# A change to a kernel

A Trainium2 kernel in Tile. Each change is traced through the code before it is run; then its result is given, and at the end why.

## The inputs

From the reference program:

~~~python
kernel_name = 'mk_xattn_ffn_d1_seqx_r4_61b588'
~~~

The reference program's inputs, by name, type and shape:

~~~text
x: float32 [4, 1024, 256]
ctx_1024: float32 [4, 77, 256]
fside_Bx16_0: float32 [4, 16]
L0_xattn_ln1_w: float32 [256]
L0_xattn_ln1_b: float32 [256]
L0_xattn_ln2_w: float32 [256]
L0_xattn_ln2_b: float32 [256]
L0_xattn_Wq: float32 [256, 1024]
L0_xattn_Wkv: float32 [256, 2048]
L0_xattn_Wout: float32 [1024, 256]
L0_ffn_Wr: float32 [256, 9]
L0_ffn_Wg: float32 [9, 256, 704]
L0_ffn_Wu: float32 [9, 256, 704]
L0_ffn_Wd: float32 [9, 704, 256]
~~~

## The kernel

This version passes the check below. Parts that the changes do not touch are left out, as marked.

~~~python
from contextlib import ExitStack
import concourse.bass as bass
import concourse.tile as tile
from concourse import mybir
from concourse.masks import make_identity
from concourse._compat import with_exitstack
F32 = mybir.dt.float32
I32 = mybir.dt.int32
U32 = mybir.dt.uint32
AF = mybir.ActivationFunctionType
ALU = mybir.AluOpType
AX = mybir.AxisListType
P = 128
# ... lines 14 to 34 left out
):
    nc = tc.nc
    B, N, D = x.shape
    J = ctx_in.shape[1]
    H = fside.shape[1]
    INNER = wq.shape[1]
    DH = INNER // H
    E, _, FF = wg.shape
    C = D // P
    NP = H // 2
    TOK = B * N
    TB = 512
    NS = TB // P
    NG = TOK // TB
    GPB = N // TB
    NF = FF // P
    FT = FF - NF * P
    HJ = H * J
    JA = 64
    JR = J - JA
    NR = 2
    HR = H // NR
    KC = NP + NR
    W = 16
    N2 = NP // 2
    NA = KC * P
    DE = D + E
    HB = TB // J
    banks = [(h, min(HB, H - h)) for h in range(0, H, HB)]
    assert banks[-1][1] * J + E <= TB
    assert N2 == 4
    assert FT == 64 and DH == 64 and C == 2 and JR <= W and H * W == NR * P and B * W == JA
# ... lines 67 to 70 left out
    FLEX = (E + 1) // 2
    NONE = (HMAX - 4 * NPAIR) // 2 - FLEX
    RARE = 1
    ROWS = E * TOK + (NONE + 1) * P
    G_EARLY = NG - 4
    EARLY = 6
    assert E * (2 * P - 1) + 2 * P * (EARLY - 1) < 2 * G_EARLY * TB
    x_v = x.flatten_outer_dims().rearrange("(g p s) d -> g p s d", p=P, s=NS)
    out_r = out.flatten_outer_dims()
    out_v = out_r.rearrange("(g p s) d -> g p s d", p=P, s=NS)
    ctx.enter_context(tc.manual_schedule())
# ... lines 82 to 87 stand in the diff
    eps_t = const.tile([P, 1], F32, name="eps_t")
    nc.vector.memset(eps_t, EPS)
    ones = const.tile([P, P], F32, name="ones")
    nc.vector.memset(ones, 1.0)
    seen = const.tile([P, E], F32, name="seen")
    nc.vector.memset(seen, 0.0)
    tab = ctx.enter_context(tc.tile_pool(name="tab", bufs=1))
    ps_mm = ctx.enter_context(tc.tile_pool(name="ps_mm", bufs=5, space=bass.MemoryType.PSUM))
    ps_sc = ctx.enter_context(tc.tile_pool(name="ps_sc", bufs=1, space=bass.MemoryType.PSUM))
    assert len(banks) == 3
    stat = ctx.enter_context(tc.tile_pool(name="stat", bufs=4))
    halves = [ExitStack() for _ in range(2)]
    ctx.enter_context(halves[1])
    attention = ctx.enter_context(ExitStack())
    BH = B // 2
    def mm_tile(name):
        return ps_mm.tile([P, TB], F32, tag="mm", name=name)
    turn_of = [0]
    def bank_tile(name):
        turn_of[0] = (turn_of[0] + 1) % 8
        if turn_of[0] < 5:
            return mm_tile(name)
        k = turn_of[0] - 5
        return ps_sc.tile([P, TB], F32, tag=f"sc{k}", name=name)
    def evict(k, dst, src):
        if k % 2:
            nc.vector.tensor_copy(dst, src)
        else:
            nc.scalar.copy(dst, src)
    g_half, u_half = {}, {}
    for i in (1, 0):
        apool = halves[i].enter_context(tc.tile_pool(name=f"apool{i}", bufs=1))
        g_half[i] = apool.tile([P, BH, C, HJ + E], F32, name=f"g{i}")
        u_half[i] = apool.tile([P, BH, KC, DE], F32, name=f"u{i}")
    g_sb = [g_half[b // BH][:, b % BH] for b in range(B)]
    u_sb = [u_half[b // BH][:, b % BH] for b in range(B)]
# ... lines 124 to 126 left out
    def warm(ks):
        for k in ks:
            nc.tensor.matmul(
                bank_tile(f"warm{k}")[:, :D], idle[:, :P], idle, start=True, stop=True
# ... lines 131 to 137 left out
    def moments(src, n, name):
        k = src.shape[1]
        st = stat.tile([P, k, 6], F32, tag="bn", name=f"bn_{name}")
        mv = stat.tile([P, k, 2], F32, tag="mv", name=f"mv_{name}")
        for i in range(k):
            nc.vector.bn_stats(st[:n, i, :], src[:n, i, :])
        for i in range(k):
            nc.vector.bn_aggr(mv[:n, i, :], st[:n, i, :])
        return mv
    pools = {}
    zs, an_of = [], []
    def open_attention():
        for name, bufs in (("xpool", 3), ("qpool", 2), ("rpool", 2)):
# ... lines 151 to 157 stand in the diff
            nc.gpsimd.memset(an[:, H * JA :], 0.0)
    xg = {}
    def load_x(g):
        xg[g] = pools["xpool"].tile([P, NS, D], F32, tag="x", name=f"x{g}")
        nc.sync.dma_start(out=xg[g], in_=x_v[g])
    zscale, zstats = {}, {}
    def query_stats(g, s):
        if g not in zstats:
            zstats[g] = stat.tile([P, NS, 6], F32, tag="bnq", name=f"bn_q{g}", bufs=2)
        return nc.vector.bn_stats(zstats[g][:, s, :], xg[g][:, s, :])
    def query_variance(g):
        st = zstats.pop(g)
        mv = stat.tile([P, NS, 2], F32, tag="mvq", name=f"mv_q{g}", bufs=2)
        for s in range(NS):
            nc.vector.bn_aggr(mv[:, s, :], st[:, s, :])
        var = stat.tile([P, NS], F32, tag="qvar", name=f"qvar{g}")
        nc.vector.tensor_scalar(var, mv[:, :, 1], 1.0 + EPS, EPS * EPS, ALU.mult, ALU.add)
        zscale[g] = [mv, var]
    def query_root(g):
        sd = stat.tile([P, NS], F32, tag="qsd", name=f"qsd{g}")
        nc.scalar.activation(sd, zscale[g][1], AF.Sqrt)
        zscale[g].append(sd)
    def query_scale(g):
        mv, _, sd = zscale[g]
# ... lines 182 to 188 stand in the diff
        nc.vector.tensor_scalar(
            zs[i % 2][:, : D - 1], xg[g][:, s, : D - 1], mv[:, s, 0:1], r[:, s : s + 1],
            ALU.subtract, ALU.mult,
        )
    def query_turn(i):
        z = zs[i % 2]
        pz = mm_tile(f"pz{i}")
        for c in range(C):
            nc.tensor.transpose(pz[:, c * P : (c + 1) * P], z[:, c * P : (c + 1) * P], ident)
        zT = zTs[i] = pools["qpool"].tile([P, C, P], F32, tag="zT", name=f"zT{i}")
        nc.scalar.copy(zT.rearrange("p c t -> p (c t)"), pz[:, : C * P])
    def scores(i, k):
        zT = zTs[i]
        h, n = banks[k]
        if k == 0:
            nmx[i] = stat.tile([P, H], F32, tag="mx", name=f"mx{i}")
        psc = pscs[k] = ps_sc.tile([P, TB], F32, tag=f"sc{k}", name=f"psc{i}_{k}")
        w = n * J + (E if h + n == H else 0)
        for c in range(C):
            nc.tensor.matmul(
                psc[:, :w], zT[:, c, :], g_sb[i // NS // GPB][:, c, h * J : h * J + w],
                start=(c == 0), stop=(c == C - 1),
            )
        nc.vector.tensor_reduce(
            nmx[i][:, h : h + n], psc[:, : n * J].rearrange("p (h j) -> p h j", h=n), AX.X,
            ALU.max, negate=True,
        )
    def exponentials(i, k):
# ... lines 217 to 226 stand in the diff
        if s == 0:
            lgs[g] = pools["rpool"].tile([P, NS, E], F32, tag="lg", name=f"lg{g}")
        n = banks[-1][1] * J
        nc.scalar.activation(
            lgs[g][:, s, :], pscs[len(banks) - 1][:, n : n + E], AF.Copy,
# ... lines 232 to 243 stand in the diff
        )
        nc.vector.tensor_tensor(
# ... lines 246 to 275 stand in the diff
        po = pos.pop(i)
        nc.vector.tensor_tensor(xg[g][:, s, :], po[:, :D], xg[g][:, s, :], ALU.add)
        nc.vector.tensor_tensor(lgs[g][:, s, :], po[:, D:DE], lgs[g][:, s, :], ALU.add)
    def residual_stats(i):
        g, s = divmod(i, NS)
        if s == 0:
            fstats[g] = stat.tile([P, NS, 6], F32, tag="bnf", name=f"bn_f{g}", bufs=2)
        nc.vector.bn_stats(fstats[g][:, s, :], xg[g][:, s, :])
    vsides = ExitStack()
    vside = vsides.enter_context(tc.tile_pool(name="vside", bufs=1))
    with ExitStack() as kvs:
        kside = kvs.enter_context(tc.tile_pool(name="kside", bufs=1))
# ... lines 288 to 300 left out
        wo_sb = vside.tile([P, NP, DE], F32, name="wo_sb")
# ... lines 302 to 304 left out
        for i in range(2):
            at = slice(i * BH, (i + 1) * BH)
            nc.sync.dma_start(out=cx[:J, at], in_=ctx_in[at].rearrange("b j d -> j b d"))
# ... lines 308 to 318 left out
        fill = kside.tile([P, ROWS * 2 // P], I32, name="fill")
        nc.gpsimd.memset(fill, NOWHERE)
        nc.gpsimd.dma_start(out=list_d.rearrange("(p n) t -> p (n t)", p=P), in_=fill)
# ... lines 322 to 330 left out
        nc.scalar.activation(csd[:J], cmv[:J, :, 1], AF.Sqrt, bias=eps_t[:J])
# ... lines 332 to 334 left out
        pc = bank_tile("pc")
        for c in range(C):
            nc.tensor.transpose(
                pc[:, 2 * c : 2 * c + 2], crows[:, c * P : (c + 1) * P], ident[:2, :2]
# ... lines 339 to 369 left out
        for b in range(B):
# ... lines 371 to 375 left out
            else:
                nc.scalar.activation(
                    cn[:J, b, :], cx[:J, b, :], AF.Identity,
                    bias=cm[:J, b : b + 1], scale=cr[:J, b : b + 1],
# ... lines 380 to 384 left out
        for c in range(C):
# ... lines 386 to 395 left out
            else:
                nc.scalar.activation(
                    cT[:, c, :], pt[:, : B * J], AF.Identity,
                    bias=cwb[:, c, 1:2], scale=cwb[:, c, 0:1],
# ... lines 400 to 498 left out
        before = const.tile([P, P], F32, name="before")
# ... lines 500 to 532 left out
        for n in range(NP):
# ... lines 534 to 539 left out
            for c in range(C):
                for t in range(2):
# ... lines 542 to 549 left out
                    at = slice(h * J, (h + 1) * J)
# ... lines 551 to 579 left out
        def turn_wo(k, c):
            pt = bank_tile(f"pwo{k}_{c}")
            for q in range(TB // P):
                nc.tensor.transpose(
                    pt[:, q * P : (q + 1) * P], wo_sb[:, k + q, c * P : (c + 1) * P], ident
                )
            evict(c, woT[:, c, k * P : k * P + TB], pt)
        def wo_logits():
            pl = bank_tile("pwl")
            for c in range(C):
                for i in range(2):
                    nc.tensor.matmul(
                        pl[i * WC : (i + 1) * WC, :], wc_all[:, c, :],
                        woT[:, c, i * TB : (i + 1) * TB], start=(c == 0), stop=(c == C - 1),
                    )
            nc.scalar.copy(wl, pl[: 2 * WC, :])
        def turn_logits():
            pt = bank_tile("pwlt")
            for q in range(QB):
                nc.tensor.transpose(
                    pt[:, q * 2 * WC : (q + 1) * 2 * WC], wl[:, q * P : (q + 1) * P],
                    ident[: 2 * WC, : 2 * WC],
                )
            nc.vector.tensor_copy(
                wo_sb[:, :, D:].rearrange("p (i q) e -> p i q e", i=2),
                pt[:, : QB * 2 * WC].rearrange("p (q i e) -> p i q e", q=QB, i=2)[:, :, :, :E],
            )
        def context_values(k):
            n = k // 2 + k % 2 * N2
            pv = bank_tile(f"pv{n}")
            for c in range(C):
                nc.tensor.matmul(
                    pv[:, : B * J], wv_sb[:, c, n * P : (n + 1) * P], cT[:, c, :],
                    start=(c == 0), stop=(c == C - 1),
                )
            src = pv[:, : B * J].rearrange("p (b j) -> p b j", b=B)
            evict(k, vals[:, n], src[:, :, 0:JA])
            evict(k, vrem[:, n, :, :JR], src[:, :, JA:J])
        def quarters_of(n, name, left, new):
            pus = [new(f"{name}_{t}") for t in range(2)]
            for k in range(2):
                for t, pu in enumerate(pus):
                    half = slice(64 * t, 64 * t + 64)
                    nc.tensor.matmul(
                        pu[64 * k : 64 * k + 64, :DE], left(n + k * N2)[half],
# ... lines 625 to 627 left out
        def first_keys(b, n, new):
            pus = quarters_of(n, f"pu{b}_{n}", lambda m: vals[:, m, b, :], new)
            for t, pu in enumerate(pus):
                evict(t, u_sb[b][:, 2 * n + t, :], pu[:, :DE])
        def other_keys(n):
            pus = quarters_of(
                n, f"pur{n}", lambda m: vrem[:, m].rearrange("p b w -> p (b w)"), bank_tile
            )
            for t, pu in enumerate(pus):
                evict(t, urem[:, 2 * n + t, :], pu[:, :DE])
        def other_keys_placed(b):
            for k in range(2):
                for q in range(2 * N2 // NR):
                    at = (2 * q + k) * W
                    nc.sync.dma_start(
                        out=u_sb[b][at : at + JR, NP:, :],
                        in_=urem[64 * k + b * W : 64 * k + b * W + JR].rearrange(
# ... lines 645 to 693 stand in the diff
            tc.add_manual_dep(
                i.ins, other.ins.name,
                mybir.DependencyInfo(mybir.DependencyClass.Sync, mybir.DependencyReason.DATA),
                reason=reason,
            )
    PRODUCT = "product"
    wide = [P, NS, E]
    routed = {}
    def small(g, name, shape=(P, NS), dt=F32):
        return pools["rpool"].tile(list(shape), dt, tag=f"r_{name}", name=f"r_{name}{g}")
    def over(t):
        return t.unsqueeze(2).to_broadcast(wide)
    def residual(g):
        nc.sync.dma_start(out=out_v[g], in_=xg[g])
        mv = stat.tile([P, NS, 2], F32, tag="mvf", name=f"mv_f{g}", bufs=2)
        st = fstats.pop(g)
# ... lines 710 to 712 left out
    def root(g):
        sd = routed[g]["sd"] = small(g, "sd")
        nc.scalar.activation(sd, routed[g]["mv"][:, :, 1], AF.Sqrt, bias=eps_t)
    def logits(g):
# ... lines 717 to 719 left out
        lg = lgs.pop(g)
# ... lines 721 to 723 left out
        yield v.tensor_reduce(mx, lg, AX.X, ALU.max)
# ... lines 725 to 727 left out
    def normalised(g):
        y = pools["rpool"].tile([P, NS, D], F32, tag="y", name=f"y{g}", bufs=1)
# ... lines 730 to 736 left out
    def choices(g):
        v = nc.vector
        pb = routed[g]["pb"]
        sm, rs = small(g, "sm"), small(g, "rs")
        yield v.tensor_reduce(sm, pb, AX.X, ALU.add)
        yield v.reciprocal(rs, sm)
        yield v.tensor_tensor(pb, pb, over(rs), ALU.mult)
        m, o = [small(g, "m0"), small(g, "m1")], [small(g, "o0", wide), small(g, "o1", wide)]
        rest, top = small(g, "rest", wide), small(g, "top")
        for k, left in enumerate((pb, rest)):
            if k:
                yield v.scalar_tensor_tensor(rest, o[0], -2.0, pb, ALU.mult, ALU.add)
            yield v.tensor_reduce(m[k], left, AX.X, ALU.max)
            yield v.tensor_tensor(o[k], left, over(m[k]), ALU.is_equal)
            yield v.tensor_tensor(o[k], o[k], rank, ALU.mult)
            yield v.tensor_reduce(top, o[k], AX.X, ALU.max)
            yield v.tensor_tensor(o[k], o[k], over(top), ALU.is_equal)
        both, rb = small(g, "both"), small(g, "rb")
        yield v.tensor_tensor(both, m[0], m[1], ALU.add)
        yield v.reciprocal(rb, both)
        sel = small(g, "sel", wide)
        yield v.tensor_tensor(sel, o[0], o[1], ALU.add)
# ... lines 759 to 772 left out
    def ranks(g):
        pp = routed[g]["pp"] = mm_tile(f"pp{g}")
        sel, cums = routed[g]["sel"], routed[g]["cums"]
        nc.tensor.matmul(
            pp[:, : NS * E], before, sel.rearrange("p s e -> p (s e)"), start=True, stop=False
        )
        nc.tensor.matmul(
            pp[:, : NS * E], ones, cums.rearrange("p s e -> p (s e)"), start=False, stop=True
        )
    def places(g):
        v = nc.vector
        o, pp, entries = (routed[g][k] for k in ("o", "pp", "entries"))
        at = small(g, "at", wide)
        yield v.tensor_tensor(
            at, pp[:, : NS * E].rearrange("p (s e) -> p s e", s=NS), base, ALU.add
        )
        for k in range(2):
            yield v.tensor_tensor(o[k], o[k], at, ALU.mult)
            place, place_i = small(g, f"pl{k}"), small(g, f"pli{k}", (P, NS), I32)
            yield v.tensor_reduce(place, o[k], AX.X, ALU.add)
            yield v.tensor_copy(place_i, place)
            for s in range(NS):
                i = nc.gpsimd.indirect_dma_start(
                    out=list_d[:, :],
                    out_offset=bass.IndirectOffsetOnAxis(ap=place_i[:, s : s + 1], axis=0),
                    in_=entries[k].bitcast(I32)[:, s, :], in_offset=None,
                    bounds_check=E * TOK - 1, oob_is_err=False,
                )
                for other in sent:
                    tc.declare_no_dep(i.ins, other.ins, reason="other places of the lists")
                sent.append(i)
# ... lines 804 to 811 left out
    tabs = {}
    def place(name, src, n, step, size, shift=None, halves=False):
# ... lines 814 to 841 left out
        at = tab.tile([P, n], F32, name=f"{name}_at")
# ... lines 843 to 852 left out
        if halves:
            two = at.rearrange("p (m h) -> p m h", h=2)
            n //= 2
            at = tab.tile([P, n], F32, name=f"{name}_both")
# ... lines 857 to 860 left out
        tabs[name] = (ei, ai)
# ... lines 862 to 868 left out
    def early_blocks():
        v = nc.vector
        yield from count_of("early")
        full = row("full")
        ends = steps.rearrange(by_pair, t=4)[:, :, 1:, 0]
        begun = tab.tile(list(ends.shape), F32, name="early_begun")
        yield v.tensor_tensor(
            begun, ends, tabs["early_count"].unsqueeze(2).to_broadcast(list(ends.shape)), ALU.is_le
        )
        yield v.tensor_reduce(full, begun, AX.X, ALU.add)
        yield from place("early", full, EARLY, P, TOK // 2)
        yield from within("early", full, EARLY, taken)
    def late_blocks():
        v = nc.vector
        yield from count_of("late")
        rows = {n: row(n) for n in ("pairs", "used", "units", "alone", "halves")}
        pairs, used, units, alone, half = rows.values()
        begun = steps
        yield v.tensor_tensor(
            begun, steps, tabs["late_count"].unsqueeze(2).to_broadcast([P, E, NU]), ALU.is_lt
        )
        yield v.tensor_reduce(pairs, begun.rearrange(by_pair, t=4)[:, :, :, 3], AX.X, ALU.add)
        yield v.tensor_tensor(pairs, pairs, taken, ALU.subtract)
        yield from place("pair", pairs, NPAIR - EARLY, P, TOK // 2, taken)
        yield from within("pair", pairs, NPAIR - EARLY, used)
        yield v.tensor_tensor(used, used, taken, ALU.add)
        yield v.tensor_scalar(used, used, 2.0, None, ALU.mult)
        yield v.tensor_reduce(units, begun.rearrange(by_unit, t=2)[:, :, :, 1], AX.X, ALU.add)
        yield v.tensor_tensor(units, units, used, ALU.subtract)
        yield from place("one", units, NONE, P, TOK, used)
        yield from within("one", units, NONE, alone)
        yield v.tensor_tensor(used, used, alone, ALU.add)
        yield v.tensor_scalar(used, used, 2.0, None, ALU.mult)
        yield v.tensor_reduce(half, begun, AX.X, ALU.add)
        yield v.tensor_tensor(half, half, used, ALU.subtract)
        yield from place("flex", half, 2 * FLEX, U, TOK, used, halves=True)
        total = tab.tile([P, 1], I32, name="flex_total")
        yield v.tensor_copy(total, tabs["flex_ends"][:, E - 1 : E])
        tabs["flex_total"] = total
    LEAD = 2
    NB_W, NB_Y = LEAD + 2, LEAD + 1
    TS = 2 * P
# ... lines 911 to 913 left out
    blocks = [(2, i, "early") for i in range(EARLY)]
    made = {"one": 0, "flex": 0}
    for i in range(NPAIR - EARLY):
        blocks.append((2, i, "pair"))
        if i < NPAIR - EARLY - LAST_PAIRS:
            kind = "flex" if i % 3 == 1 and made["flex"] < FLEX - RARE else "one"
            blocks.append((1, made[kind], kind))
            made[kind] += 1
    assert made == {"one": NONE, "flex": FLEX - RARE} and RARE == 1 and LAST_PAIRS > 3
    NBLK = len(blocks)
    blocks.append((1, FLEX - RARE, "flex"))
    lists = {1: list_d[:, :], 2: list_d.rearrange("(r h) t -> r (h t)", h=2)}
    wgus, downs, xTs, cos = {}, {}, {}, {}
    hids, wds, yins, ids = [], [], [], []
    late = {}
    def of(tiles, j):
        return tiles[j % len(tiles)] if j < NBLK else late[id(tiles)]
    def open_late():
        attention.close()
        pool = ctx.enter_context(tc.tile_pool(name="late", bufs=1, side="right"))
        for key, shape, name in (
            ("w2", [P, C, 2 * FF], "w2"), ("d2", [P, NF + 1, D], "d2"),
# ... lines 936 to 939 left out
        ):
            late[key] = pool.tile(shape, F32, name=name)
        for t in (late["d2"], late[id(wds)]):
            nc.gpsimd.memset(t[0:64, NF, :], 0.0)
        for key in (id(yins), "co"):
            nc.gpsimd.memset(late[key], 0.0)
    def open_experts():
        for name, bufs in (("wpool", LEAD + 1), ("fpool", 1), ("spool", 2)):
            pools[name] = ctx.enter_context(tc.tile_pool(name=name, bufs=bufs))
        f = pools["fpool"]
        hids.extend(f.tile([P, NF + 1, TS], F32, name=f"hid{i}") for i in range(2))
        wds.extend(f.tile([P, NF + 1, D], F32, name=f"wd{i}") for i in range(NB_W))
        yins.extend(f.tile([P, 2, D], F32, name=f"yin{i}") for i in range(NB_Y))
        ids.extend(f.tile([P, b[0], 2], I32, name=f"ids{j}") for j, b in enumerate(blocks))
        for t in hids + wds:
# ... lines 955 to 961 stand in the diff
        )
        two = kind == "flex"
# ... lines 964 to 982 stand in the diff
        )
# ... lines 984 to 989 stand in the diff
            out=dst, out_offset=None, in_=src,
            in_offset=bass.IndirectOffsetOnAxis(ap=offsets, axis=0), **kw,
        )
    def tokens(j):
        nh, i, kind = blocks[j]
        got = gather(
            ids[j].rearrange("p h t -> p (h t)"), lists[nh], tabs[kind][1][:, i : i + 1]
        )
        if j in (0, EARLY):
            after(got, sent, "all places of the lists")
    def inputs(j):
        for h in range(blocks[j][0]):
            bound = TOK if j >= EARLY else G_EARLY * TB
            gather(of(yins, j)[:, h, :], y_d[:bound, :], ids[j][:, h, 0:1], bound)
    def turned_tile(j):
        xT = xTs[j] = late["xT"] if j >= NBLK else pools["spool"].tile(
# ... lines 1006 to 1012 stand in the diff
            for q in range(0, P, Q):
                yield nc.vector.transpose(
                    xT[q : q + Q].rearrange("p c (h t) -> p h c t", t=P)[:, :nh, :, a : a + Q],
                    of(yins, j)[a : a + Q].rearrange("p h (c d) -> p h c d", d=P)[
                        :, :nh, :, q : q + Q
                    ],
                )
    def turn(j):
        nh, xT = blocks[j][0], turned_tile(j)
        px = ps_sc.tile([P, TB], F32, tag="sc0", name=f"px{j}").rearrange("p (c t) -> p c t", c=C)
        for c in range(C):
            for h in range(nh):
                nc.tensor.transpose(
                    px[:, c, h * P : (h + 1) * P], of(yins, j)[:, h, c * P : (c + 1) * P], ident
                )
        nc.scalar.copy(xT[:, :, : nh * P], px[:, :, : nh * P])
    UP = [FF + FB + f * P for f in range(FA // P)] + [FF + FT + f * P for f in range(NF - FA // P)]
    def hidden_pair(j, also={}, upcoming=iter(())):
        (w,), xT, hid = wgus.pop(j), xTs.pop(j), hids[j % 2]
        for f in range(NF + 1):
            pg = mm_tile(f"pg{j}_{f}").rearrange("p (g t) -> p g t", g=2)
            for g, at in enumerate((f * P, UP[f]) if f < NF else (f * P,)):
                for c in range(C):
                    nc.tensor.matmul(
                        pg[:, g, :], w[:, c, at : at + P], xT[:, c, :],
                        start=(c == 0), stop=(c == C - 1),
                    )
            sl = pools["spool"].tile([P, TS], F32, tag="sl", name=f"sl{j}_{f}")
            if f < NF:
                nc.scalar.activation(sl, pg[:, 0, :], AF.Silu)
                nc.vector.tensor_tensor(hid[:, f, :], pg[:, 1, :], sl, ALU.mult)
            else:
                nc.scalar.activation(sl[64:128, :], pg[0:64, 0, :], AF.Silu)
                nc.vector.tensor_tensor(
                    hid[64:128, NF, :], pg[64:128, 0, :], sl[64:128, :], ALU.mult
                )
            pump()
            if f > 1:
                advance(upcoming, 4)
            for fn in also.get(f, ()):
                fn()
# ... lines 1054 to 1057 left out
    def hidden_one(j, upcoming=iter(())):
        ws, xT = wgus.pop(j), xTs.pop(j)
        hs = hss[j] = late["hs"] if j >= NBLK else pools["spool"].tile(
            [P, FF], F32, tag="hs", name=f"hs{j}", bufs=1
        )
        pgs = {}
        for k, (at, n) in (("g", (0, FA)), ("u", (FF + FB, FA)), ("b", (FA, 2 * FB))):
            pgs[k] = mm_tile(f"ps{k}{j}")
            for c in range(C):
                for w, rows in zip(ws, lanes(ws)):
                    nc.tensor.matmul(
                        pgs[k][rows, :n], xT[:, c, rows], w[:, c, at : at + n],
# ... lines 1070 to 1072 left out
        advance(upcoming, 8)
# ... lines 1074 to 1081 left out
    def hidden_turn(j):
        hs, hid = hss.pop(j), of(hids, j)
        for k in range(0, NF + 1, 3):
            ph = mm_tile(f"ph{j}_{k}")
            for q in range(3):
                at = min((k + q) * P, FF - P)
                nc.tensor.transpose(ph[:, q * P : (q + 1) * P], hs[:, at : at + P], ident)
# ... lines 1089 to 1091 left out
            else:
                nc.scalar.copy(hid[:, k : k + 3, :P], src)
    def down(j):
        ds, hid, nh = downs.pop(j), of(hids, j), blocks[j][0]
        co = cos[j] = late["co"] if j >= NBLK else pools["spool"].tile(
            [P, 2, D], F32, tag="co", name=f"co{j}", bufs=3
        )
        for h in range(nh):
            po = down_tile(j, h)
            for f in range(NF + 1):
                for d, rows in zip(ds, lanes(ds)):
                    at = slice(h * P + rows.start, h * P + rows.stop)
                    nc.tensor.matmul(
                        po[rows, :D], hid[:, f, at], d[:, f, :], start=(f == 0), stop=(f == NF)
                    )
            nc.vector.tensor_scalar(
                co[:, h, :], po[:, :D], ids[j].bitcast(F32)[:, h, 1:2], None, ALU.mult
            )
    def down_tile(j, h):
        po_next[0] = 3 - po_next[0]
        return ps_sc.tile([P, TB], F32, tag=f"sc{po_next[0]}", name=f"po{j}_{h}")
    def split(j):
        if blocks[j][2] != "flex":
            return
        alone[j] = pools["fpool"].tile([P, 2], I32, name=f"alone{j}")
        for h, off in enumerate((nowhere[1], nowhere[0])):
            nc.vector.tensor_scalar(alone[j][:, h : h + 1], ids[j][:, 0, 0:1], off, None, ALU.add)
# ... lines 1119 to 1124 left out
    def adding(j, rows):
        sent = []
        for h in range(blocks[j][0]):
            i = nc.gpsimd.indirect_dma_start(
                out=out_r, out_offset=bass.IndirectOffsetOnAxis(ap=rows_of(j, h, rows), axis=0),
                in_=cos[j][:, h, :], in_offset=None, bounds_check=TOK - 1, oob_is_err=False,
                compute_op=ALU.add,
# ... lines 1132 to 1134 left out
            sent.append(i)
    STEP, HOLD = 6, 3
    rest, held = [], [0]
    def pump():
# ... lines 1139 to 1141 left out
        for _ in range(STEP if rest else 0):
            got = next(rest[0], None)
            if got is None:
                rest.pop(0)
                if not rest:
                    fetch()
                return
            if got is PRODUCT:
# ... lines 1150 to 1156 stand in the diff
            ("inputs", inputs, LEAD), ("tokens", tokens, LEAD + 2),
        ):
            if name == "inputs":
                while ahead["tokens"] < min(now[0] + LEAD + 1, end):
# ... lines 1161 to 1167 stand in the diff
    def late_ready():
        return "flex_total" in tabs
    def advance(what, n=None):
        for _ in range(n) if n is not None else iter(int, 1):
            if next(what, None) is None:
                return True
        return False
    def routing(g):
        yield from residual(g)
        root(g)
        yield from logits(g)
        exponential(g)
        yield from normalised(g)
        yield from choices(g)
        yield from listed(g)
    def listed(g):
        yield PRODUCT
# ... lines 1185 to 1244 stand in the diff
                advance(residual(q))
                root(q)
            if g + 1 < NG:
                query_root(g + 1)
# ... lines 1249 to 1257 stand in the diff
                advance(normalised(q))
            if g + 2 < NG:
                load_x(g + 2)
        if early is not None:
# ... lines 1262 to 1283 stand in the diff
    for j in range(LAST):
        now[0] = j
        if j == EARLY:
            assert not rest
            open_late()
        fetch()
        if j == EARLY + 1:
            count = nc.values_load(
                tabs["flex_total"][0:1, 0:1], min_val=0, max_val=2 * FLEX
            )
        if j == RARE_AT - 1:
            tokens(NBLK)
            inputs(NBLK)
        if j == RARE_AT:
            weights(NBLK)
# ... lines 1299 to 1305 stand in the diff
            turn(j + 1)
        advance(upcoming)
        if j:
            split(j + 1)
            down(j - 1)
            for r in rounds_of(j - 1):
                adding(*r)
        if blocks[j][0] == 1:
            hidden_turn(j)
        if j == RARE_AT:
            split(NBLK)
            with tc.If(count > 2 * (FLEX - RARE)):
                turn(NBLK)
# ... lines 1319 to 1322 left out
        elif j > RARE_AT and rare:
            adding(*rare.pop(0))
    assert not rare
    hidden_pair(LAST, {1: [lambda: down(LAST - 1), lambda: adding(*rounds_of(LAST - 1)[0])]})
# ... lines 1327 to 1335 left out
def kernel(**inputs):
# ... lines 1337 to 1343 left out
    for name in _INS:
        a = _np.ascontiguousarray(inputs[name])
        arrays[f"in_{name}_dram"] = a
        args.append(nc.dram_tensor(f"in_{name}_dram", a.shape, _mybir.dt.from_np(a.dtype), kind="ExternalInput").ap())
    for i, (shape, dtype) in enumerate(_OUTS):
        dt = _mybir.dt.from_np(_np.dtype(dtype))
        args.append(nc.dram_tensor(f"out_{i}_dram", shape, dt, kind="ExternalOutput").ap())
# ... lines 1351 to 1355 left out
~~~

## The check

Each version is built for the chip and then run in the instruction-level simulator with its race detector on. The run must end, and the outputs must be finite and agree with the reference within bounds. A version can fail by a data race, a semaphore race, a deadlock, NaN or inf, wrong values, a read of memory that it has not written, or a refusal by the build. The simulator fills memory that was never written with NaN and refuses most reads of bytes that still belong to an earlier tile. Tile gives a tile its slot at its first write; tiles of one tag take their slots in the order in which the code first writes them, while other ready work may be reordered; a deadlock over slots is found when the kernel is built.

## Change 1, to the kernel above

~~~diff
--- before.py
+++ after.py
@@ -82,6 +82,7 @@
     const = ctx.enter_context(tc.tile_pool(name="const", bufs=1))
     dram = ctx.enter_context(tc.tile_pool(name="dram", bufs=1, space=bass.MemoryType.DRAM))
     y_d = dram.tile([TOK, D], F32, name="y_d")
+    a_d = [dram.tile([P, NA], F32, name=f"a_d{i}") for i in range(2)]
     list_d = dram.tile([ROWS, 2], I32, name="list_d")
     ident = const.tile([P, P], F32, name="ident")
     make_identity(nc, ident)
@@ -151,7 +152,7 @@
             pools[name] = attention.enter_context(tc.tile_pool(name=name, bufs=bufs, side="right"))
         q = pools["qpool"]
         zs.extend(q.tile([P, D], F32, name=f"z{i}", bufs=1) for i in range(2))
-        an_of.extend(q.tile([P, NA], F32, name=f"an{i}", bufs=1) for i in range(2))
+        an_of.append(q.tile([P, NA], F32, name="an", bufs=1))
         for z in zs:
             nc.gpsimd.memset(z[:, D - 1 : D], 1.0)
         for an in an_of:
@@ -182,7 +183,7 @@
         r = stat.tile([P, NS], F32, tag="qr", name=f"qr{g}")
         nc.vector.reciprocal(r, sd)
         zscale[g] = (mv, r, sd)
-    zTs, exs, ans, lgs, aTs, nmx, fstats, pscs = {}, {}, {}, {}, {}, {}, {}, {}
+    zTs, exs, sms, lgs, aTs, nmx, fstats, pscs = {}, {}, {}, {}, {}, {}, {}, {}
     def query(i):
         g, s = divmod(i, NS)
         mv, r, _ = zscale[g]
@@ -217,10 +218,11 @@
         h, n = banks[k]
         if k == 0:
             exs[i] = pools["qpool"].tile([P, H, J], F32, tag="ex", name=f"ex{i}")
+            sms[i] = stat.tile([P, H], F32, tag="sm", name=f"sm{i}")
         for q in range(n):
             nc.scalar.activation(
                 exs[i][:, h + q, :], pscs[k][:, q * J : (q + 1) * J], AF.Exp,
-                bias=nmx[i][:, h + q : h + q + 1],
+                bias=nmx[i][:, h + q : h + q + 1], accum_out=sms[i][:, h + q : h + q + 1],
             )
     def queries_logits(i):
         g, s = divmod(i, NS)
@@ -232,12 +234,10 @@
             scale=zscale[g][2][:, s : s + 1],
         )
     def attention_weights(i):
-        ex = exs.pop(i)
-        sm = stat.tile([P, H], F32, tag="sm", name=f"sm{i}")
-        nc.vector.tensor_reduce(sm, ex, AX.X, ALU.add)
+        ex, sm = exs.pop(i), sms.pop(i)
         rs = stat.tile([P, H], F32, tag="rs", name=f"rs{i}")
         nc.vector.reciprocal(rs, sm)
-        an = ans[i] = an_of[i % 2]
+        an = an_of[0]
         nc.vector.tensor_tensor(
             an[:, : H * JA].rearrange("p (h j) -> p h j", h=H), ex[:, :, 0:JA],
             rs.unsqueeze(2).to_broadcast([P, H, JA]), ALU.mult,
@@ -246,30 +246,27 @@
             an[:, H * JA :].rearrange("p (h w) -> p h w", w=W)[:, :, :JR], ex[:, :, JA:J],
             rs.unsqueeze(2).to_broadcast([P, H, JR]), ALU.mult,
         )
-    TURNS = [(k, min(4, KC - k)) for k in range(0, KC, 4)]
-    pas = {}
+    Q = 32
+    NQ = P // Q
     def weights_turn(i):
-        for k, m in TURNS:
-            pa = pas[k] = mm_tile(f"pa{i}_{k}")
-            for q in range(m):
-                nc.tensor.transpose(
-                    pa[:, q * P : (q + 1) * P], ans[i][:, (k + q) * P : (k + q + 1) * P], ident
-                )
-    def weights_copy(i, t):
-        if t == 0:
-            aTs[i] = pools["qpool"].tile([P, KC, P], F32, tag="aT", name=f"aT{i}")
-        k, m = TURNS[t]
-        nc.scalar.copy(
-            aTs[i][:, k : k + m, :].rearrange("p k t -> p (k t)"), pas[k][:, : m * P]
-        )
+        turned = pools["qpool"].tile([P, NQ, Q, KC], F32, tag="anT", name=f"anT{i}", bufs=1)
+        nc.vector.transpose(
+            turned.rearrange("p q t k -> p q k t"), an_of[0].rearrange("p (k q t) -> p q k t", q=NQ, t=Q)
+        )
+        aT = aTs[i] = pools["qpool"].tile([P, NQ, Q * KC], F32, tag="aT", name=f"aT{i}")
+        there = a_d[i % 2]
+        nc.sync.dma_start(out=there, in_=turned.rearrange("p q t k -> p (q t k)"))
+        by_key = there.rearrange("(a i) (q m) -> q i a m", i=Q, q=NQ)
+        for q in range(NQ):
+            nc.sync.dma_start(out=aT[q * Q : (q + 1) * Q], in_=by_key[q])
     pos = {}
     def values(i):
         b = i // NS // GPB
-        aT = aTs.pop(i)
+        aT = aTs.pop(i).rearrange("p a (t k) -> p (a t) k", k=KC)
         po = pos[i] = mm_tile(f"po{i}")
         for n in range(KC):
             nc.tensor.matmul(
-                po[:, :DE], aT[:, n, :], u_sb[b][:, n, :], start=(n == 0), stop=(n == KC - 1)
+                po[:, :DE], aT[:, :, n], u_sb[b][:, n, :], start=(n == 0), stop=(n == KC - 1)
             )
     def attended(i):
         g, s = divmod(i, NS)
@@ -645,49 +642,49 @@
                             "p (r q) d -> p r q d", r=NR
                         )[:, :, q, :],
                     )
-        EARLY_V = 5
-        QB = TB // P
-        for n in range(EARLY_V):
-            if n < 2:
-                for c in range(C):
-                    turn_wo(n * QB, c)
-            elif n == 3:
-                wo_logits()
-            context_values(n)
-            if n == 3:
-                for q in range(NS):
-                    query_stats(0, q)
-                query_variance(0)
-                query_root(0)
-                query_scale(0)
-        turn_logits()
         def fill(*what, new=mm_tile):
             for b, n in what:
                 first_keys(b, n, new)
-        context_values(EARLY_V)
-        fill((0, 0), (1, 0), (2, 0), (3, 0), new=bank_tile)
+        def first_scores(k):
+            scores(0, k)
+            exponentials(0, k)
+        QB = TB // P
+        for q in range(NS):
+            query_stats(0, q)
+        query_variance(0)
+        query_root(0)
+        query_scale(0)
         nc.scalar.activation(junk, eps_t, AF.Exp)
-        context_values(EARLY_V + 1)
-        fill((0, 1), (1, 1), new=bank_tile)
-        context_values(EARLY_V + 2)
+        for n in range(2):
+            for c in range(C):
+                turn_wo(n * QB, c)
+            context_values(n)
+        query(0)
+        context_values(2)
+        query(1)
+        wo_logits()
+        query_turn(0)
+        context_values(3)
+        turn_logits()
+        context_values(4)
+        first_scores(0)
+        context_values(5)
+        first_scores(1)
+        fill((0, 0))
+        first_scores(2)
+        query_turn(1)
+        queries_logits(0)
+        fill((0, 1))
+        context_values(6)
+        attention_weights(0)
+        weights_turn(0)
+        context_values(7)
         for n in range(N2):
             other_keys(n)
         for b in range(B):
             other_keys_placed(b)
-        query(0)
-        fill((0, 2), (1, 2))
-        query_turn(0)
-        query(1)
-        fill((0, 3), (1, 3))
-        for k in range(len(banks)):
-            scores(0, k)
-            exponentials(0, k)
-            if k == 0:
-                fill((2, 1), (3, 1))
-                query_turn(1)
-            else:
-                fill((1 + k, 2))
-    left = [(2, 3), (3, 3)]
+        fill((0, 2), (0, 3))
+    left = {(i, k): [(i, k)] if k else [(i, 3), (i, 0)] for i in range(1, B) for k in range(3)}
     sent = []
     def after(i, others, reason):
         for other in others:
@@ -955,7 +952,8 @@
             nc.gpsimd.memset(t[0:64, NF, :], 0.0)
         for t in yins:
             nc.gpsimd.memset(t, 0.0)
-    def weights(j):
+    partly = []
+    def weights(j, in_parts=False):
         _, i, kind = blocks[j]
         w = late["w"] if j >= NBLK else pools["wpool"].tile(
             [P, C, 2 * FF], F32, tag="wgu", name=f"wgu{j}"
@@ -964,19 +962,25 @@
         wgus[j] = (w, late["w2"]) if two else (w,)
         downs[j] = (of(wds, j), late["d2"]) if two else (of(wds, j),)
         at = 2 * i if two else i
-        load(tabs[kind][0][0:1, at : at + 1], w, downs[j][0])
+        parts = load(tabs[kind][0][0:1, at : at + 1], w, downs[j][0])
+        if in_parts:
+            partly.append(parts)
+        else:
+            advance(parts)
     def weights_upper(j):
         _, i, kind = blocks[j]
         if kind == "flex":
-            load(tabs[kind][0][0:1, 2 * i + 1 : 2 * i + 2], late["w2"], late["d2"])
+            advance(load(tabs[kind][0][0:1, 2 * i + 1 : 2 * i + 2], late["w2"], late["d2"]))
     def load(number, w, d):
         e = nc.values_load(number, engines=[mybir.EngineType.SP], min_val=0, max_val=E - 1)
         wg_v = wg.rearrange("e (c p) f -> e p c f", p=P)[bass.ds(e, 1)].rearrange("o p c f -> (o p) c f")
         wu_v = wu.rearrange("e (c p) f -> e p c f", p=P)[bass.ds(e, 1)].rearrange("o p c f -> (o p) c f")
         nc.sync.dma_start(out=w[:, :, 0:FF], in_=wg_v)
+        yield True
         nc.sync.dma_start(out=w[:, :, FF : FF + FT], in_=wu_v[:, :, NF * P :])
         nc.sync.dma_start(out=w[:, :, FF + FT : FF + FB], in_=wu_v[:, :, FA : NF * P])
         nc.sync.dma_start(out=w[:, :, FF + FB :], in_=wu_v[:, :, 0:FA])
+        yield True
         nc.sync.dma_start(
             out=d[:, 0:NF, :],
             in_=wd[bass.ds(e, 1), 0 : NF * P, :].rearrange("o (f p) d -> p (o f) d", p=P),
@@ -984,6 +988,7 @@
         nc.sync.dma_start(
             out=d[64:128, NF, :], in_=wd[bass.ds(e, 1), NF * P : FF, :].rearrange("o p d -> (o p) d")
         )
+        yield True
     def gather(dst, src, offsets, bound=None):
         kw = {} if bound is None else dict(bounds_check=bound - 1, oob_is_err=False)
         return nc.gpsimd.indirect_dma_start(
@@ -1006,7 +1011,6 @@
             [P, C, TS], F32, tag="xT", name=f"xT{j}"
         )
         return xT
-    Q = 32
     def turning(j):
         nh, xT = blocks[j][0], turned_tile(j)
         for a in range(0, P, Q):
@@ -1150,7 +1154,7 @@
                 held[0] = HOLD
                 return
     ahead = {"weights": 0, "inputs": 0, "tokens": 0, "weights_upper": 0}
-    def fetch():
+    def fetch(in_parts=False):
         end = NBLK if late_ready() else EARLY
         for name, fn, lead in (
             ("weights", weights, LEAD), ("weights_upper", weights_upper, LEAD + 1),
@@ -1161,7 +1165,7 @@
                     tokens(ahead["tokens"])
                     ahead["tokens"] += 1
             while ahead[name] < min(now[0] + lead + 1, end):
-                fn(ahead[name])
+                fn(ahead[name], in_parts) if name == "weights" else fn(ahead[name])
                 ahead[name] += 1
     now = [0]
     po_next = [2]
@@ -1185,60 +1189,55 @@
         ranks(g)
         yield from places(g)
     N_SUB = NG * NS
+    LAG = 2
     chosen, early = None, None
     for i in range(N_SUB + 1):
         g, s = divmod(i, NS)
         now_on = i < N_SUB
-        q = g - 1
+        d = i - LAG
+        gr, sr = divmod(i - 1, NS)
+        q = gr - 1
         if now_on:
+            if s == 3 and g + 1 < NG:
+                query_scale(g + 1)
             if i:
                 scores(i, 0)
-                if i < 3:
-                    fill(left[i - 1])
+                fill(*left.get((i, 0), ()))
                 exponentials(i, 0)
-            if i > 1:
-                residual_stats(i - 2)
+            if d > 0:
+                residual_stats(d - 1)
             if i:
                 scores(i, 1)
+                fill(*left.get((i, 1), ()))
             if 0 < i < N_SUB - 1:
                 query(i + 1)
             if i:
+                exponentials(i, 1)
                 scores(i, 2)
-        if i:
-            weights_turn(i - 1)
-            weights_copy(i - 1, 0)
-            weights_copy(i - 1, 1)
-        if i == 2:
-            vsides.close()
-        if now_on and i:
-            exponentials(i, 1)
-        if 0 < i < N_SUB - 1:
-            query_turn(i + 1)
-        if now_on and i:
-            exponentials(i, 2)
-        if i:
-            weights_copy(i - 1, 2)
-        if now_on:
-            queries_logits(i)
-            if s == 1 and q > 0:
-                ranks(q - 1)
-            if i == (G_EARLY + 1) * NS + 2:
-                early = early_blocks()
-                advance(early, 2)
+                fill(*left.get((i, 2), ()))
+            if i == B - 1:
+                vsides.close()
+            if 0 < i < N_SUB - 1:
+                query_turn(i + 1)
+            if i:
+                exponentials(i, 2)
+                queries_logits(i)
         else:
+            residual_stats(d - 1)
             turn(0)
+        if i and sr == 1 and q > 0:
+            ranks(q - 1)
+        if i - 1 == (G_EARLY + 1) * NS + 2:
+            early = early_blocks()
+            advance(early, 2)
+        if d >= 0:
+            values(d)
+        if now_on and s == 0 and g + 1 < NG:
+            for k in range(NS):
+                query_stats(g + 1, k)
+        if i and sr == 0 and q > 0:
             advance(chosen)
-            ranks(q - 1)
-            residual_stats(i - 2)
-        if i:
-            values(i - 1)
-        if now_on and s == 0:
-            if g + 1 < NG:
-                for k in range(NS):
-                    query_stats(g + 1, k)
-            if q > 0:
-                advance(chosen)
-        if now_on and s == 1:
+        if i and sr == 1:
             if g + 1 < NG:
                 query_variance(g + 1)
             if q >= 0:
@@ -1249,9 +1248,7 @@
             nc.scalar.activation(junk, eps_t, AF.Exp)
             if q > 0:
                 advance(places(q - 1))
-        if now_on and s == 2:
-            if g + 1 < NG:
-                query_scale(g + 1)
+        if i and sr == 2:
             if q >= 0:
                 advance(logits(q))
                 exponential(q)
@@ -1262,22 +1259,34 @@
             if advance(early, 7):
                 early = None
                 now[0] = -1
-                fetch()
-        if now_on and s == 3 and q >= 0:
+                fetch(in_parts=True)
+        elif partly and advance(partly[0], 1):
+            partly.pop(0)
+        if i and sr == 3 and q >= 0:
             chosen = choices(q)
             advance(chosen, 14)
-        if now_on:
+        if now_on and i:
             attention_weights(i)
-        if i:
-            attended(i - 1)
-        if i == BH * GPB * NS:
+            weights_turn(i)
+        if d >= 0:
+            attended(d)
+        if i == BH * GPB * NS + 1:
             halves[0].close()
             open_experts()
-    turn(1)
-    advance(places(NG - 2))
-    residual_stats(N_SUB - 1)
-    rest.append(routing(NG - 1))
-    rest.append(late_blocks())
+    advance(chosen)
+    residual_stats(N_SUB - 2)
+    for parts in partly:
+        advance(parts)
+    def last_values():
+        values(N_SUB - 1)
+        attended(N_SUB - 1)
+        residual_stats(N_SUB - 1)
+        rest.append(routing(NG - 1))
+        rest.append(late_blocks())
+    in_first = {
+        0: [lambda: ranks(NG - 2)], 1: [lambda: advance(places(NG - 2)), last_values],
+        3: [lambda: turn(1)],
+    }
     LAST = NBLK - 1
     RARE_AT = NBLK - LAST_PAIRS
     assert all(blocks[j][2] != "flex" for j in range(RARE_AT - 2, NBLK))
@@ -1299,7 +1308,7 @@
             weights_upper(NBLK)
         upcoming = turning(j + 1) if j >= EARLY else iter(())
         if blocks[j][0] == 2:
-            hidden_pair(j, upcoming=upcoming)
+            hidden_pair(j, {} if j else in_first, upcoming)
         else:
             hidden_one(j, upcoming)
         if 0 < j < EARLY:
~~~

### Trace

**Step 1. Hunks in order.**
- DRAM tiles `a_d0`, `a_d1` of [128, NA] are added.
- `an_of` drops from two tiles to one, `an`.
- `ans` is replaced by `sms`. Exp gains `accum_out` into stat tag `sm`, and the `tensor_reduce` sum goes.
- `weights_turn` becomes a VectorE 32×32 transpose into `anT` (bufs=1), one DMA to `a_d[i % 2]`, and four DMAs into `aT`. `values` reads `aT[:, :, n]`.
- The prologue is reordered. It now also does the weights of sub-tile 0. `left` becomes a dict.
- `load` becomes a generator; `weights` and `fetch` take `in_parts`; `Q` moves up.
- The main loop runs values with `LAG = 2`, and routing is keyed on `sr`, `gr`. `vsides.close()` and `halves[0].close()` move.
- The tail moves into `in_first`, called from `hidden_pair(0)`.

**Step 2. Sizes.** `N2 == 4` gives NP=8 and H=16. `H * W == NR * P` gives W=16, and `B * W == JA` gives B=4. KC=10, NA=1280, D=256. H·JA=1024 plus H·W=256 is 1280. The qpool loses one 5120-byte `an` and gains one 5120-byte `anT`, so SBUF is level.

**Step 3. Does the new turn give the same matrix?** The input view `"p (k q t) -> p q k t"` has column k·128+q·32+t. The output view has q step 320, k step 1, t step 10. In block (a; q, k), `turned[32a+t', q, i, k] = an[32a+i, k*128+q*32+t']`. The Trainium skill's VectorE page describes the DVE transpose as a grid of independently transposed 32×32 blocks, which is this reading. Row 32a+t' of `there` holds columns q·320+i·10+k. `by_key[q]` is [t', a, m], landing in `aT[q*32+t', a, i*10+k]`. The view `p (a t) k` gives `aT[key, token, k] = an[token, k*128+key]`: the a step is 320 = 32·10, so the merge is legal. The element at key 37 (q=1, t'=5), token 70 (a=2, i=6), k=9 comes from row 69, column 320+69=389; that row holds `an[64+6, 9*128+32+5]`. It matches.

**Step 4. Operand legality.** Both transpose views are p plus three free dims ending in 32, as in `turning`. Each DMA destination steps partitions in dim 0 only, 32 rows, inner run 320 contiguous floats. The matmul operand `aT[:, :, n]` is 128×128 with step 10 in SBUF. fp32 has no fast weight load to lose, and the step costs only time.

**Step 5. Are the DRAM round trips ordered?** Store, then four loads, all from `nc.sync`. Queue order does not order two DMAs by the DMA page, so a completion wait is needed. `a_d` are pool tiles like `y_d`, so the store→load RAW and the load(i)→store(i+2) WAR are tracked accesses, and Tile generates the semaphores. The padding of `an` (columns past JR in each 16) is zeroed by the memset over `an_of` and is never overwritten, so every byte transposed is written.

**Step 6. Slots for `an`, `anT`, `aT`.** `attention_weights(1)` rewrites `an` after transpose(0), a tracked WAR. Transpose(1) into the single `anT` waits for store(0), issued earlier. `aT` has two slots. At i=2, `values(0)` precedes `weights_turn(2)`, so tiles 1 and 2 are live. At i=N_SUB, `values(N_SUB-2)` runs and N_SUB-1 stays live for `last_values`; the attention pool closes only at j=EARLY. Every wait points backwards in issue order.

**Step 7. Softmax sum.** `sms[i]` is created at k=0. Sixteen columns are written over the banks (0..2) before `attention_weights(i)` pops it. Each accumulator covers the same J exponentials that the removed reduction summed.

**Step 8. Prologue producers.** `context_values(k)` writes n = 0,4,1,5,2,6,3,7. `fill((0,0))` needs 0 and 4 (k=0,1), and `(0,1)` needs 1 and 5 (k=2,3). `(0,2)` needs k=4,5, and `(0,3)` needs k=6,7; all are earlier. `turn_logits` precedes the first fill, and `wo_logits` follows both `turn_wo` pairs. `queries_logits(0)` reads the `sc2` tile; could a `bank_tile` have taken that slot? Only `query_turn(1)`, with an `mm` tile, lies between, so no `bank_tile` asks for that slot before the read. The call of `open_attention` is not printed, but `query_stats(0, q)` needed its xpool tile in the old position as well. The load of x0 must stand in the unprinted part above the hunk.

**Step 9. Remaining fills.** i=1..3 each cover n=3,0 then 1 then 2. At i=3 the k=2 fill precedes `if i == B - 1: vsides.close()`. Batch 1 is first used far later.

**Step 10. Query side.** At i=2 (sr=1) come variance and root of group 1. At i=3 `query_scale(1)` comes first, then `query(4)`. A middle group behaves alike.

**Step 11. Residual and routing phases.** The last sub-tile of group g-1 is 4g-1: attended at i=4g+1, statistics at i=4g+2 (`d-1 = 4g-1`), emitted before `residual(q)` in that same trip. Logits and normalising follow at 4g+3, and then `load_x(g+2)` takes the freed third slot. `lg` has two slots: g-1 and g at i=4g, with g-2 consumed at 4g-1. `chosen` is set at sr=3 and drained at sr=0 before `ranks` at sr=1.

**Step 12. Half closing.** At i=N_SUB/2+1, d=N_SUB/2-1 is the last use of `u_half[0]`, and `values(d)` precedes `halves[0].close()`.

**Step 13. Early blocks.** They start at i=4(NG-3)+3, after `places(NG-5)` at sr=1, so all G_EARLY groups are listed. About ten trips of seven steps remain. The step counts of `count_of` and `place` are left out. `fetch` then supplies blocks 0 and 1, enough for `turn(0)` and `turn(1)`.

**Step 14. Split loads.** A generator unfinished in the loop is drained by `for parts in partly` before `hidden_pair(0)`, so `wgu0`, `wgu1` and their down weights have all writers emitted before their first read. Loads are not interleaved between generators.

**Step 15. Tail.** Statistics: N_SUB-3 at the last trip, N_SUB-2 after it, N_SUB-1 in `last_values`. Ranks and places reach NG-3 in the loop, NG-2 in `in_first`, NG-1 in `routing`. `turn(1)` at f=3 uses `sc0`, free since px0 was copied. `assert not rest` at j=EARLY loses only two pumps. NF+1=6 fits `hidden_turn` and the bank widths, so 36 pumps of six become 34, about 204 steps, less the holds. The exact demand is partly unprinted.

**Step 16. Weighing.** No printed line shows a fault. The riskiest new access is the DRAM round trip through `a_d[i % 2]`; `a_d = [dram.tile(...)]` puts it under Tile's dependency tracking. The remaining risks are unprinted step counts against `assert not rest` and the early fetch. The forecast is a pass.

Verdict before the run: it passes the check (chance of passing: 80 in 100).

### Result

The version passed the check.

## Why change 1 passed

A near version read memory that it had not written, or went out of bounds:

~~~text
RuntimeError: Attempt to read data for sbuf tensor wgu0_3214 (id: 515) accessed memory that's potentially conflicting with
  - g0_97 (line 121, id: 12)
~~~

From that version to this one:

~~~diff
--- before.py
+++ after.py
@@ -977,9 +977,9 @@
         wu_v = wu.rearrange("e (c p) f -> e p c f", p=P)[bass.ds(e, 1)].rearrange("o p c f -> (o p) c f")
         nc.sync.dma_start(out=w[:, :, 0:FF], in_=wg_v)
-        yield
+        yield True
         nc.sync.dma_start(out=w[:, :, FF : FF + FT], in_=wu_v[:, :, NF * P :])
         nc.sync.dma_start(out=w[:, :, FF + FT : FF + FB], in_=wu_v[:, :, FA : NF * P])
         nc.sync.dma_start(out=w[:, :, FF + FB :], in_=wu_v[:, :, 0:FA])
-        yield
+        yield True
         nc.sync.dma_start(
             out=d[:, 0:NF, :],
@@ -989,5 +989,5 @@
             out=d[64:128, NF, :], in_=wd[bass.ds(e, 1), NF * P : FF, :].rearrange("o p d -> (o p) d")
         )
-        yield
+        yield True
     def gather(dst, src, offsets, bound=None):
         kw = {} if bound is None else dict(bounds_check=bound - 1, oob_is_err=False)
~~~

The split weight load could most easily have broken. `load` is now a generator, so its DMAs are emitted only as it is stepped. `advance` decides that a generator is finished by `if next(what, None) is None`, so a bare `yield`, which gives None, looks like the end. This rule comes from the code. `yield True` keeps the three parts alive. `advance(parts)` in `weights`, the stepping of `partly[0]` and the drain `for parts in partly` then run to real exhaustion, and all six DMAs of a load are emitted.

The near version differs only in those three yields. There the first step emits `w[:, :, 0:FF]` and `advance` returns True. `partly.pop(0)` drops the generator, and a plain `advance(parts)` stops at the same place. The columns of `wgu0` from FF on, and the down weights, get no write. `hidden_pair(0)` reads the up columns through `UP`. Those bytes still belong to `g0`, whose pool `halves[0].close()` released just before `open_experts()`, and the message names exactly `wgu0` against `g0`. That the unwritten up columns are the bytes it met is likely, since the message gives no columns.

The DRAM round trip through `a_d` holds as well. The skill's DMA page says that one queue does not order a dependent DMA, and Tile tracks the pool tiles and adds the waits.

On a chip. No chip run of this version is shown, and a pass in the simulator leaves that open.

The trace in hindsight. Step 14 looked at the right place and its conclusion is true, but it did not test the yielded value against `is None` in `advance`, the one fact that decides the near version. Steps 8, 13 and 15 rested on left-out lines: the load of x0, the step counts of `count_of` and `place`, and the routing demand. The pass settles these for this build: `assert not rest` held, the early fetch came in time and x0 was loaded. It also settles the slot waits for `anT` and `aT` and the layout in step 3.

To carry over. When a function that issues loads becomes a generator, check what each `yield` returns against the driver's end test; here a None yield under `next(what, None) is None` silently drops the remaining DMAs.
